# A change to a kernel

A Trainium2 kernel in raw Bass. Each change is traced through the code before it is run; then its result is given, and at the end why.

## The inputs

From the reference program:

~~~python
kernel_name = 'mk_gnn_ffn_d2_gnn_r16_b7a4e7'
~~~

The reference program's inputs, by name, type and shape:

~~~text
x: float32 [6250, 256]
src: int32 [100000]
dst: int32 [100000]
edge_attr_64: float32 [100000, 64]
L0_gnn_W_fc: float32 [256, 256]
L0_gnn_W_e: float32 [64, 256]
L0_gnn_attn_h: float32 [8, 32]
L0_gnn_attn_e: float32 [8, 32]
L0_gnn_attn_t: float32 [8, 32]
L0_gnn_bias: float32 [8, 32]
L0_ffn_sW1: float32 [256, 256]
L0_ffn_sb1: float32 [256]
L0_ffn_sW2: float32 [256, 128]
L0_ffn_sb2: float32 [128]
L0_ffn_sW3: float32 [128, 256]
L0_ffn_sb3: float32 [256]
L0_ffn_eW1: float32 [4, 256, 128]
L0_ffn_eb1: float32 [4, 128]
L0_ffn_eW2: float32 [4, 128, 64]
L0_ffn_eb2: float32 [4, 64]
L0_ffn_eW3: float32 [4, 64, 256]
L0_ffn_eb3: float32 [4, 256]
L0_ffn_gW: float32 [256, 4]
L0_ffn_gb: float32 [4]
L1_gnn_W_src: float32 [256, 256]
L1_gnn_gamma: float32 [256]
L1_gnn_beta: float32 [256]
L1_ffn_router_w: float32 [32, 256]
L1_ffn_router_b: float32 [32]
L1_ffn_W1: float32 [32, 256, 64]
L1_ffn_b1: float32 [32, 64]
L1_ffn_W2: float32 [32, 64, 256]
L1_ffn_b2: float32 [32, 256]
~~~

## The kernel

This version passes the check below. Parts that the changes do not touch are left out, as marked.

~~~python
from contextlib import ExitStack, contextmanager
import concourse.bass as bass
from concourse import mybir
fp32 = mybir.dt.float32
bf16 = mybir.dt.bfloat16
i32 = mybir.dt.int32
u32 = mybir.dt.uint32
ALU = mybir.AluOpType
ACT = mybir.ActivationFunctionType
AX = mybir.AxisListType
P = 125
N, E, D = 6250, 100000, 256
NT = N // P
# ... lines 14 to 18 left out
KD = D // 128
# ... lines 20 to 22 left out
NE, EH = 32, 64
HB = NE * EH // 128
NR = N + 2 + EP
RB = (N + 2 + 127) // 128
QB = 112
UT = 16
TL = (N + NE * 127) // 128
PW = D + 3
# ... lines 31 to 37 left out
ds = bass.ds
PARTS = (slice(0, 112), slice(112, P))
SL = 3
GS = 5
# ... lines 42 to 47 stand in the diff
def hold(eng, sem, value, pace):
    eng.wait_ge(sem, value)
    eng.sem_inc(pace, 1)
def rotate(eng, n, slots, first, rest):
# ... lines 52 to 76 left out
def program(nc, x, src, dst, edge_attr, W_fc, W_e, attn_h, attn_e, attn_t, bias, sW1, sb1, sW2, sb2, sW3, sb3,
            eW1, eb1, eW2, eb2, eW3, eb3, gW, gb, W_src, gamma, beta, router_w, router_b, W1, b1, W2, b2, out):
    ctx = ExitStack()
# ... lines 80 to 89 left out
    SORTD = dram("rows_by_expert", (TL * 128, PW))
    with ctx:
        def sb(stack, name, shape, dt=fp32):
            return stack.enter_context(nc.sbuf_tensor(name, shape, dt))
        def ps(stack, name, shape, dt=fp32):
            return stack.enter_context(nc.psum_tensor(name, shape, dt))
        current = []
        def sem(name):
            current[-1][1].append(current[-1][0].enter_context(nc.semaphore(name)))
            return current[-1][1][-1]
        def gather_sem(name):
            return ctx.enter_context(nc.semaphore(name))
# ... lines 102 to 112 left out
        def sems(name, n):
            return [sem(f"{name}{k}") for k in range(n)]
        sem.gather = lambda name, n=1: [gather_sem(f"{name}{k}") for k in range(n)]
        pace = {e: ctx.enter_context(nc.semaphore(f"pace_{e}")) for e in ("pe", "act", "dve", "pool", "sp")}
# ... lines 117 to 119 left out
        ident = sb(ctx, "ident", [128, 128])
        iota = sb(ctx, "iota", [128, 128])
        below = sb(ctx, "below", [128, 128])
        epsc = sb(ctx, "epsc", [128, 1])
        FIRSTI = sb(ctx, "FIRSTI", [128, NT], i32)
        IDI = sb(ctx, "IDI", [128, RB], i32)
# ... lines 126 to 133 left out
        GX = sb(ctx, "GX", [128, max(NT * D, SL * UT * (D + H0), RB * PW)])
        xm_in, bi_in = sem.gather("xm_in", len(XPARTS)), sem.gather("bias_in")[0]
        with ExitStack() as early:
# ... lines 137 to 140 left out
            with phase():
                constants(nc, sem, ident, iota, below, epsc, FIRSTI)
                front(nc, sb, ps, sem, sems, x, src, dst, edge_attr, W_fc, attn_h, attn_t, W_e, attn_e, GX, a_in, ident,
                      iota, below, epsc, FT, ETD, STARTD, PRED, CONTD, CONTP, RANKD, MEAN[0:P, :], RSTD[0:P, :], ST[0:P, :],
# ... lines 145 to 147 left out
            with phase():
                attend(nc, sb, ps, sem, sems, pace, FT, PRED, CONTU, WHOLE, GX, a_in, ident, iota, SRCT, RELT, GOES, BASEI, ACC,
                       F, ffn_weights(F, sW1, sb1, sW2, sb2, sW3, sb3, eW1, eb1, eW2, eb2, eW3, eb3, gW, gb), GE,
                       (x, IDI, xm_in, bias, F["BI"], bi_in), ST)
            with phase():
                gated_experts(nc, sb, ps, sem, sems, x, ACC, IDI, XND, F, xm_in, bi_in, GX, ST, MEAN, RSTD, ident, iota, epsc,
                              SORTD)
        ACC = sb(ctx, "ACC1", [128, KD * NR])
        WM = sb(ctx, "WMEAN", [128, KD, D])
        RWI = sb(ctx, "RWI", [128, KD, 128 + NE])
        ONEM = sb(ctx, "ONEM", [128, 128])
        RBB = sb(ctx, "RBB", [128, NE])
        LG = sb(ctx, "LGA", [128, RB, NE])
        with phase():
# ... lines 162 to 175 stand in the diff
        @block.gpsimd
        def _(pool):
            nc.gpsimd.memset(ident[:, :], 0.0).then_inc(set0, 1)
            nc.gpsimd.memset(below[:, :], 1.0).then_inc(set0, 1)
            nc.gpsimd.memset(epsc[:, :], EPS)
            nc.gpsimd.memset(FIRSTI[:, :], SKIP)
            nc.gpsimd.iota(iota[:, :], pattern=[[1, 128]], base=0, channel_multiplier=0,
                           allow_small_or_imprecise_dtypes=True)
            pool.wait_ge(set0, 2)
            nc.gpsimd.affine_select(out=ident[:, :], in_=ident[:, :], compare_op=ALU.not_equal, fill=1.0,
                                    base=0, pattern=[[-1, 128]], channel_multiplier=1)
            nc.gpsimd.affine_select(out=below[:, :], in_=below[:, :], compare_op=ALU.is_gt, fill=0.0,
                                    base=0, pattern=[[1, 128]], channel_multiplier=-1)
def row_stats(nc, ST, X, i, pitch=D):
    nc.vector.bn_stats(ST[:, ds(i * 6, 6)], X[:, ds(i * pitch, D)])
def block_of(GX, i, n=1):
    return GX[:, i * PW:(i + n) * PW].rearrange("p (m d) -> p m d", d=PW)[:, :, 0:D]
def width(g):
    return min(GT, RB - g * GT)
def front(nc, sb, ps, sem, sems, x, src, dst, edge_attr, W_fc, attn_h, attn_t, W_e, attn_e, GX, a_in, ident, iota, below,
# ... lines 196 to 199 left out
    WX = D + 2 * H0
# ... lines 201 to 207 left out
    with ExitStack() as s:
        X = GX[0:P, 0:NT * D]
        W = sb(s, "Wext", [128, KD, WX])
# ... lines 211 to 276 left out
        pT = ps(s, "pT", [128, 512])
# ... lines 278 to 281 left out
        pH = ps(s, "pH", [128, 512])
        pQ = ps(s, "pQ", [128, 512])
        idx_set, ld, q_in, w_in, we_in = sem("idx_set"), sem("dst_in"), sem("src_in"), sem("w_in"), sem("we_in")
        x_in = sems("x_in", NX)
# ... lines 286 to 291 left out
        f_ready, row_ready, stored = sem("f_ready"), sem("row_ready"), sems("row_stored", 2)
        e_in, e_T, e_copied = sems("attr_in", ER), sems("attr_T", 2), sems("attr_Tcopied", 2)
# ... lines 294 to 312 left out
        with nc.Block() as block:
            @block.sync
            def _(sp):
# ... lines 316 to 325 left out
                def load(c):
                    k, j = c % ER, c * (C * DE)
                    if c >= ER:
                        sp.wait_ge(e_T[1], c - ER + 1)
                    sp.dma_start(ebuf[k][0:112, :], ev[0:112, j:j + C * DE]).then_inc(e_in[k], 16)
                    sp.dma_start(ebuf[k][112:EF, :], ev[112:EF, j:j + C * DE]).then_inc(e_in[k], 16)
                    if c * C < EL:
                        sp.dma_start(ebuf[k][EF:EP, :], el[:, j:j + C * DE]).then_inc(e_in[k], 16)
                    else:
                        sp.sem_inc(e_in[k], 16)
# ... lines 336 to 341 left out
                sp.dma_start(W[:, :, 0:D], W_fc.rearrange("(k p) n -> p k n", p=128)).then_inc(w_in, 16)
                sp.dma_start(AH[:, :], attn_h.rearrange("h d -> (h d)").partition_broadcast(128)).then_inc(w_in, 16)
                sp.dma_start(AT[:, :], attn_t.rearrange("h d -> (h d)").partition_broadcast(128)).then_inc(w_in, 16)
# ... lines 345 to 347 left out
                sp.dma_start(AE[:, :], attn_e.rearrange("h d -> (h d)").partition_broadcast(128)).then_inc(we_in, 16)
# ... lines 349 to 358 left out
                sp.dma_start(DXI[1:EP, 0:1], dv[:, ES - 1:ES], allow_slow_non_contiguous=True).then_inc(ld, 16)
                sp.dma_start(DXI[0:EF - 1, ES + 1:ES + 2], dv[1:EF, 0:1], allow_slow_non_contiguous=True).then_inc(ld, 16)
# ... lines 361 to 416 left out
            def _(pe):
# ... lines 418 to 487 left out
                for c in range(NCH):
# ... lines 489 to 494 left out
                    if c == early + 2:
                        pe.wait_ge(rtot, 1)
                        nc.tensor.matmul(pT[:, 0:1], below[:, :], TOTR[:, :], start=True, stop=True).then_inc(rpre, 1)
                    if c == late:
                        for b in range(NQ):
# ... lines 500 to 503 left out
                            nc.tensor.transpose(pF[b % 2][:, 128:128 + QB], GQ[:, b, :], ident[0:QB, 0:QB]).then_inc(rq_T, 1)
# ... lines 505 to 508 left out
            def _(act):
                def copy_edges(c):
                    if c >= 2:
                        act.wait_ge(sc_ready, c - 1)
                    for h in range(2):
                        act.wait_ge(e_T[h], c + 1)
                        w = C // 4 * EP
                        nc.scalar.activation(eT[c % 2][:, h * w:(h + 1) * w], pE[h][:, 0:w], ACT.Copy).then_inc(e_copied[h], 1)
                def keep(c):
# ... lines 518 to 520 left out
                    nc.scalar.activation(V[:, c * C * H0:(c + 1) * C * H0], pS[:, 0:C * H0], ACT.Copy).then_inc(v_ready, 1)
                def root(q):
                    act.wait_ge(stats_done, q + 1)
                    a = slice(q * XC, (q + 1) * XC)
                    nc.scalar.activation(SD[:, a], MV[:, a, 1], ACT.Sqrt, bias=epsc[0:P, :]).then_inc(sd_done, 1)
                def copy_turned(g):
# ... lines 527 to 529 left out
                    nc.scalar.activation(xnT[g % 2][:, :], pT[:, 0:GT * KD * P], ACT.Copy).then_inc(xT_ready, 1)
# ... lines 531 to 558 left out
                def ranks(c):
# ... lines 560 to 563 left out
                    if c == 13:
                        act.wait_ge(rk_out, 16)
                        act.dma_start(RQ[:, :, :], rq).then_inc(rq_in, 16)
                        act.dma_start(BASEF[:, :], RANKD.rearrange("(o t p) -> o t p", o=1, p=EP)[:, :, 0],
                                      allow_slow_non_contiguous=True).then_inc(rq_in, 16)
                    if c == 14:
                        act.dma_start(NEXQ[QB - 1:QB, 0:NQ - 1], rq[0:1, 1:NQ, 0],
                                      allow_slow_non_contiguous=True).then_inc(rq_in, 16)
                        act.dma_start(NEXQ[0:QB - 1, :], rq[1:QB, :, 0], allow_slow_non_contiguous=True).then_inc(rq_in, 16)
                act.wait_ge(idx_set, 1)
                act.dma_start(SNI[0:P - 1, :], ds32[1:P, 0:1], allow_slow_non_contiguous=True).then_inc(dv_in, 16)
# ... lines 575 to 591 left out
            def _(dve):
# ... lines 593 to 599 left out
                dve.sem_inc(idx_set, 1)
# ... lines 601 to 684 left out
                dve.wait_ge(w_in, 48)
# ... lines 686 to 824 left out
def attend(nc, sb, ps, sem, sems, pace, FT, PRED, CONTU, WHOLE, GX, g_in, ident, iota, SRCT, RELT, GOES, BASEI, ACC,
           FFN, weights, GE, more, ST):
    NCH = ES // UT
    HT = UT // 2
    RW = D + H0
    with ExitStack() as s:
# ... lines 831 to 837 left out
        SC = sb(s, "SCT", [EP, H0, UT])
# ... lines 839 to 877 left out
        pre_in = sems("pre_in", SL)
        pre_free = sem("pre_free")
        e_ready, u_ready, v_ready, x_ready = sem("scores_T"), sem("scores_U"), sem("scores_less_max"), sem("scores_exp")
# ... lines 881 to 885 left out
        fc_ready, val_ready = sems("firsts_ready", 2), sems("firsts_done", 2)
        prod, pfree = sems("aprod", NBK), sems("abank_free", NBK)
# ... lines 888 to 893 left out
        x, IDI, xm_in, bias, BI, bi_in = more
        with nc.Block() as block:
            @block.gpsimd
            def _(pool):
# ... lines 898 to 915 left out
                for t in range(GF * UT, ES):
                    c, m = divmod(t, UT)
                    if t == GS * UT:
# ... lines 919 to 921 left out
                        nc.gpsimd.memset(PADT[:, PW - 1:PW], float(SKIP)).then_inc(fw_set, 1)
# ... lines 923 to 940 left out
            def _(sp):
                pv = PRED.rearrange("(t p) h -> p t h", p=EP)
                def load(c, k, i, more=True):
                    sp.wait_ge(pre_free, c + 1)
                    sp.dma_start(PRE[k][:, :, :], pv[:, ds(c * UT, UT), :]).then_inc(pre_in[k], 16)
# ... lines 946 to 953 left out
            def _(act):
                regs = [[act.alloc_register(f"abase{h}_{m}") for m in range(HT)] for h in range(2)]
# ... lines 956 to 978 left out
                def finish(h, n):
                    act.wait_ge(val_ready[h], n)
                    for j in range(HT):
                        r = act.snap(regs[h][j], min_val=0, max_val=N + 1)
                        nc.scalar.activation(acc[:, :, ds(r, 1)], VAL[h][:, :, j:j + 1], ACT.Copy)
# ... lines 984 to 1012 left out
            def _(pe):
# ... lines 1014 to 1026 left out
                    nc.tensor.matmul(pQ[:, 128:128 + UT], HSELT[:, :], R["be"][:, :], start=True, stop=True).then_inc(bu_ready, 1)
# ... lines 1028 to 1041 left out
                def rest(c, k, i, more):
# ... lines 1043 to 1055 left out
                    pe.sem_inc(hot_free, 1)
# ... lines 1057 to 1062 left out
            def _(dve):
# ... lines 1064 to 1072 left out
                dve.sem_inc(set_ready, 1)
# ... lines 1074 to 1081 left out
                def scores(c, k, i):
# ... lines 1083 to 1086 left out
                    dve.sem_inc(pre_free, 1)
# ... lines 1088 to 1107 left out
                def sums(c):
                    dve.wait_ge(x_ready, c + 1)
# ... lines 1110 to 1143 left out
                    nc.vector.tensor_tensor(R["sb"][:, :], ends_of(GQ), XA[:, 1, :], ALU.mult)
# ... lines 1145 to 1157 left out
                    nc.vector.tensor_tensor(R["be"][:, :], R["sb"][:, :], R["sn"][:, :], ALU.mult)
# ... lines 1159 to 1225 left out
def sum_segments(nc, sb, ps, sem, sems, pace, tag, TABLE, ident, iota, SRCT, RELT, BASEI, ACC, weight, W, GX, router_w,
                 router_b, RWI, ONEM, RBB, LG):
    K = 8
# ... lines 1229 to 1232 left out
    with ExitStack() as s:
# ... lines 1234 to 1240 left out
        xT = [sb(s, f"lxT{k}", [128, D]) for k in range(2)]
# ... lines 1242 to 1245 left out
        hot = sems(f"onehot_{tag}", 2)
        prod, pfree = sem(f"prod_{tag}"), sem(f"sum_bank_free_{tag}")
        w_in, rw_in = sem(f"mean_w_in_{tag}"), sem("router_w_in")
# ... lines 1249 to 1254 left out
        with nc.Block() as block:
            @block.sync
            def _(sp):
                sp.dma_start(RWN[:, :], router_w[:, :]).then_inc(rw_in, 16)
                sp.dma_start(RBB[:, :], router_b.partition_broadcast(128)).then_inc(w_in, 16)
                sp.dma_start(W[:, :, :], weight.rearrange("(k p) n -> p k n", p=128)).then_inc(w_in, 16)
                sp.wait_ge(w_in, 32)
# ... lines 1262 to 1321 left out
            def _(act):
                def turned(i):
# ... lines 1324 to 1326 left out
                    nc.scalar.activation(xT[i % 2][:, :], pX[:, 0:D], ACT.Copy).then_inc(xt_ready, 1)
# ... lines 1328 to 1344 left out
            def _(dve):
                nc.vector.memset(ONEM[:, :], 1.0).then_inc(ones_set, 1)
# ... lines 1347 to 1356 left out
                regs = [dve.alloc_register(f"base_{tag}{m}") for m in range(K)]
                acc = ACC[:, :].rearrange("p (c r) -> p c r", c=KD)
                def old_logits(i):
                    dve.wait_ge(l_ready, i + 1)
                    nc.vector.tensor_copy(LG[:, i, :], pL[:, 0:NE]).then_inc(l_read, 1)
# ... lines 1362 to 1406 left out
def gated_experts(nc, sb, ps, sem, sems, x, ACC, IDI, XND, F, x_in, bi_in, GX, ST, MEAN, RSTD, ident, iota, epsc, SORTD):
    NB = NG * EH2 // 128
    GW_ = GT * 128
# ... lines 1410 to 1425 left out
    with ExitStack() as s:
# ... lines 1427 to 1434 left out
        c_ready, r_ready, kc_ready, kr_ready = sem("rows_centred"), sem("rows_scaled"), sem("kept_centred"), sem("kept_scaled")
        cleared = sem("sorted_cleared")
        xn = [sb(s, f"fxn{k}", [128, D]) for k in range(GT)]
        xT = [sb(s, f"fxT{k}", [128, KD, GW_]) for k in range(2)]
# ... lines 1439 to 1450 left out
        pT = ps(s, "fpT", [128, 512])
# ... lines 1452 to 1454 left out
        pO = ps(s, "fpO", [128, 512])
        pY = ps(s, "fpY", [128, 512])
        xn_ready, t_ready, x_ready = sem("fxn_ready"), sem("fxT_psum"), sem("fxT_ready")
        l_ready, w_ready, wt_ready, wt_copied, wb_ready, ex_ready, gx_ready = (
            sem("glogits"), sem("gweights"), sem("gwT"), sem("gwT_copied"), sem("gw_spread"), sem("gexp"), sem("gexp_in"))
        e2_ready, e2w_ready, o_ready = sem("e2_ready"), sem("e2w_ready"), sem("fout")
        o_read, l_read = sem("fout_read"), sem("glogits_read")
        m_ready = sems("fmid", 3)
        m_read = sems("fmid_read", 3)
        NM = KD + 1 + NG + NB
        bank = [n % 3 for n in range(NM)]
        per = [bank.count(b) for b in range(3)]
        with nc.Block() as block:
            @block.sync
            def _(sp):
                sp.dma_start(SORTD.rearrange("(t p) c -> p t c", p=128),
                             PADT[:, :].unsqueeze(1).to_broadcast([128, TL, PW])).then_inc(cleared, 16)
                sp.wait_ge(cleared, 16)
            @block.gpsimd
            def _(pool):
                nc.gpsimd.memset(GX[:, SL * UT * (D + H0):RB * PW], 0.0).then_inc(x_pad, 1)
# ... lines 1476 to 1491 left out
            def _(dve):
# ... lines 1493 to 1517 left out
                def scale(r):
                    dve.wait_ge(r_ready, r + 1)
# ... lines 1520 to 1591 left out
                def added(g):
                    w = width(g)
                    dve.wait_ge(o_ready, g + 1)
                    v = block_of(GX, g * GT, w)
                    nc.vector.tensor_tensor(v, v, pO[:, 0:w * D].rearrange("p (m d) -> p m d", d=D), ALU.add).then_inc(o_read, 1)
# ... lines 1597 to 1646 left out
            def _(act):
                def normed(g, k):
                    w = width(g)
                    act.wait_ge(t_ready, g + 1)
                    nc.scalar.activation(xT[k][:, :, 0:w * 128].rearrange("p c (k q) -> p k c q", q=128),
                                         pT[:, 0:w * KD * 128].rearrange("p (k c q) -> p k c q", c=KD, q=128),
                                         ACT.Copy).then_inc(x_ready, 1)
# ... lines 1654 to 1661 left out
                def root(r):
                    act.wait_ge(c_ready, r + 1)
                    o = rows_of(*parts[r])
                    nc.scalar.activation(SD[0][:, o], MV[0][:, o, 1], ACT.Sqrt, bias=epsc[:, :]).then_inc(r_ready, 1)
                def kept(n):
                    act.wait_ge(kc_ready, n + 1)
                    i0, i1 = pieces[n]
                    nc.scalar.activation(SD[1][:, i0:i1], MV[1][:, i0:i1, 1], ACT.Sqrt, bias=epsc[:, :]).then_inc(kr_ready, 1)
# ... lines 1670 to 1686 left out
                def rest(g, k, more):
                    w = width(g) * 128
                    def mid(n, to, b):
                        act.wait_ge(m_ready[bank[n]], g * per[bank[n]] + n // 3 + 1)
                        nc.scalar.activation(to, pM[bank[n]][:, 0:w], ACT.Relu, bias=b).then_inc(m_read[bank[n]], 1)
# ... lines 1692 to 1702 left out
                    act.wait_ge(m_read[bank[NM - 1]], (g + 1) * per[bank[NM - 1]] + 1)
                    act.sem_inc(e2_ready, 1)
# ... lines 1705 to 1723 left out
            def _(pe):
                for b in range(3):
                    pe.sem_inc(m_read[b], 1)
                pe.sem_inc(o_read, 1)
                pe.sem_inc(l_read, 1)
                pe.sem_inc(wt_copied, 1)
# ... lines 1730 to 1745 left out
                def logits(g, k):
                    pe.wait_ge(x_ready, g + 1)
# ... lines 1748 to 1765 left out
                def rest(g, k, more):
                    wide, w = width(g), width(g) * 128
                    def mid(n, pairs):
                        pe.wait_ge(m_read[bank[n]], g * per[bank[n]] + n // 3 + 1)
                        for c, (one, v) in enumerate(pairs):
                            last = nc.tensor.matmul(pM[bank[n]][:, 0:w], one, v, start=(c == 0), stop=(c == len(pairs) - 1))
                        last.then_inc(m_ready[bank[n]], 1)
                    def halves(n, b):
                        pe.wait_ge(m_read[bank[n]], g * per[bank[n]] + n // 3 + 1)
# ... lines 1775 to 1777 left out
                        last.then_inc(m_ready[bank[n]], 1)
# ... lines 1779 to 1796 left out
                    for b in range(NB):
# ... lines 1798 to 1800 left out
                        if b < wide:
                            if b == 0:
                                pe.wait_ge(o_read, g + 1)
                            nc.tensor.matmul(pO[:, b * D:(b + 1) * D], wT[k][WROW:WROW + NG + 1, b * 128:(b + 1) * 128],
# ... lines 1805 to 1807 left out
                    pe.wait_ge(m_read[bank[KD + NG]], g * per[bank[KD + NG]] + (KD + NG) // 3 + 2)
                    for m in range(wide):
                        a = slice(m * 128, (m + 1) * 128)
                        nc.tensor.matmul(pO[:, m * D:(m + 1) * D], h2[:, a], S3[:, :], start=False, stop=False)
                    pe.wait_ge(e2w_ready, g + 1)
                    for m in range(wide):
                        a = slice(m * 128, (m + 1) * 128)
                        for b in range(NB):
                            last = nc.tensor.matmul(pO[:, m * D:(m + 1) * D], e2w[:, b, a], E3[:, b, :], start=False,
                                                    stop=(m == wide - 1 and b == NB - 1))
# ... lines 1818 to 1824 stand in the diff
    CH = 5
    FULL = RB * 128 / N
    ZC = ACC[:, :].rearrange("p (c n) -> p c n", c=KD)
    def blocks_of(q):
        return slice(q * CH * GT, min((q + 1) * CH * GT, RB))
    with ExitStack() as s:
# ... lines 1831 to 1833 left out
        SC = sb(s, "SC", [128, KD])
        SH = sb(s, "SH", [128, KD])
        MV = sb(s, "MVd", [128, RB, 2])
        SD = sb(s, "SDd", [128, RB])
        bank = [ps(s, f"mpT{k}", [128, 512]) for k in range(K)]
        pC = ps(s, "rpC", [128, 512])
        pZ = bank[0:2 * GT]
        nmr, w_in, m_in = sem("mean_over_sd"), sem("bn_w_in"), sem("expert_w_in")
        x_ready, a_ready, z_ready, t_ready, b_read = (sems("mxn_ready", K), sems("msum_ready", K), sems("mz_ready", K),
                                                      sems("mz_T", K), sems("mz_copied", K))
        agg, sq, scaled = sem("bn_agg"), sem("bn_sqrt"), sem("bn_scaled")
        with ExitStack() as one:
            BST = sb(one, "BST", [128, KD, RB, 6])
            NMR = sb(one, "NMR", [128, RB])
            RSR = sb(one, "RSR", [128, RB])
            xn = [sb(one, f"mxn{k}", [128, D]) for k in range(K)]
            z = [sb(one, f"mz{k}", [128, D]) for k in range(K)]
# ... lines 1851 to 1859 stand in the diff
                    dve.drain()
                    nc.vector.scalar_tensor_tensor(NMR[:, :], MEAN[:, 0:RB], -1.0, RSR[:, :], ALU.mult, ALU.mult).then_inc(nmr, 1)
                    def columns(i):
                        dve.wait_ge(b_read[i % K], i // K + 1)
# ... lines 1864 to 1866 left out
                    for i in range(RB):
                        m = i % K
                        dve.wait_ge(a_ready[m], i // K + 1)
                        dve.wait_ge(x_ready[m], i // K + 1)
                        nc.vector.scalar_tensor_tensor(z[m][:, :], bank[m][:, 0:D], RDQ[:, i:i + 1], xn[m][:, :], ALU.mult,
# ... lines 1872 to 1878 left out
                        nc.vector.bn_aggr(BMV[:, c, :], BST[:, c, :, :].rearrange("p g f -> p (g f)"))
                    dve.drain()
                    nc.vector.tensor_tensor(SH[:, :], BMV[:, :, 0], BMV[:, :, 0], ALU.mult)
                    dve.drain()
# ... lines 1883 to 1889 stand in the diff
                    nc.vector.tensor_tensor(SC[:, :], SC[:, :], GA[:, :], ALU.mult)
                    dve.drain()
                    nc.vector.scalar_tensor_tensor(SH[:, :], BMV[:, :, 0], FULL, SC[:, :], ALU.mult, ALU.mult)
                    dve.drain()
                    nc.vector.tensor_tensor(SH[:, :], BE[:, :], SH[:, :], ALU.subtract).then_inc(scaled, 1)
                @block.scalar
                def _(act):
                    act.wait_ge(nmr, 1)
                    def normed(i):
# ... lines 1899 to 1901 left out
                        nc.scalar.activation(xn[m][:, :], GX[:, i * PW:i * PW + D], ACT.Identity, bias=NMR[:, i:i + 1],
                                             scale=RSR[:, i:i + 1]).then_inc(x_ready[m], 1)
                    for i in range(K):
                        normed(i)
                    for i in range(RB):
                        m = i % K
                        act.wait_ge(t_ready[m], i // K + 1)
                        nc.scalar.activation(ZC[:, :, i * 128:(i + 1) * 128],
                                             bank[m][:, D:2 * D].rearrange("p (c q) -> p c q", c=KD), ACT.Copy).then_inc(b_read[m], 1)
# ... lines 1911 to 1913 left out
                    nc.scalar.activation(SC[:, :], SH[:, :], ACT.Sqrt, bias=epsc[:, :]).then_inc(sq, 1)
                @block.tensor
                def _(pe):
# ... lines 1917 to 1927 left out
                    for i in range(RB):
# ... lines 1929 to 1932 left out
                        for c in range(KD):
                            last = nc.tensor.transpose(bank[m][:, D + c * 128:D + (c + 1) * 128], z[m][:, c * 128:(c + 1) * 128],
                                                       ident[:, :])
# ... lines 1936 to 1949 left out
        TEF = sb(s, "TEF", [1, TL])
        TEG = sb(s, "TEG", [1, TL])
        put, pos_ready, id_set = sem.gather("tokens_sorted")[0], sem("positions"), sem("ids_set")
        zr_ready, zt_ready, x_kept, v_ready, sd_ready = (sem("zr_ready"), sem("zT_psum"), sem("rows_kept"), sem("var_ready"),
                                                         sem("sd_ready"))
        rs_ready, l_read = sem("rstd_ready"), sem("rlogits_read")
        def rows_psum(i):
            return pZ[i % (2 * GT)][:, 0:KD * (128 + NE)].rearrange("p (c q) -> p c q", c=KD)[:, :, 0:128]
        cnt_ready, pre_ready, pay_ready = sem("expert_counts"), sem("expert_prefix"), sem("payload_rows")
        XP = GX[:, 0:RB * PW].rearrange("p (m d) -> p m d", d=PW)
        with nc.Block() as block:
            @block.sync
            def _(sp):
                sp.wait_ge(zr_ready, NGR)
                n = 0
                for k in range(KD):
                    for q in range(4):
                        a = slice(q * NE // 4, (q + 1) * NE // 4)
                        sp.dma_start(M1[:, k, :].rearrange("p (e h) -> p e h", h=EH)[:, a, :],
                                     W1[a, k * 128:(k + 1) * 128, :].rearrange("e p h -> p e h")).then_inc(m_in, 16)
                        n += 16
                sp.dma_start(M2[0:EH, :, :], W2.rearrange("e h d -> h e d")).then_inc(m_in, 16)
                sp.dma_start(M2[EH:EH + 1, :, :], b2.rearrange("(o e) d -> o e d", o=1)).then_inc(m_in, 16)
                sp.wait_ge(m_in, n + 32)
            @block.gpsimd
            def _(pool):
                nc.gpsimd.iota(IDEC[:, :], pattern=[[-1, NE]], base=NE, channel_multiplier=0,
# ... lines 1977 to 1980 left out
                pool.wait_ge(pos_ready, 1)
                pool.wait_ge(pay_ready, 1)
                for i in range(RB):
                    pool.indirect_dma_start(SORTD[:, :], bass.IndirectOffsetOnAxis(ap=POSI[:, i:i + 1], axis=0),
                                            GX[:, i * PW:(i + 1) * PW], None, bounds_check=TL * 128 - 1, oob_is_err=False
                                            ).then_inc(put, 16)
            @block.scalar
            def _(act):
                def relu(g):
                    k, w = g % 2, width(g) * 128
                    if g >= 2:
                        act.wait_ge(zt_ready, g - 1)
                    for c in range(KD):
                        last = nc.scalar.activation(zr[k][:, c, 0:w], ZC[:, c, g * GW_:g * GW_ + w], ACT.Relu,
                                                    bias=SH[:, c:c + 1], scale=SC[:, c:c + 1])
                    last.then_inc(zr_ready, 1)
                def keep(g):
                    act.wait_ge(zt_ready, g + 1)
                    for i in range(g * GT, g * GT + width(g)):
                        last = nc.scalar.activation(GX[:, i * PW:i * PW + D].rearrange("p (c q) -> p c q", c=KD), rows_psum(i),
                                                    ACT.Copy)
                    last.then_inc(x_kept, 1)
                def roots(q):
                    o = blocks_of(q)
                    act.wait_ge(v_ready, min((q + 1) * CH, NGR))
                    nc.scalar.activation(SD[:, o], MV[:, o, 1], ACT.Sqrt, bias=epsc[:, :]).then_inc(sd_ready, 1)
# ... lines 2007 to 2016 left out
                nc.scalar.activation(XP[:, :, D], MV[:, :, 0], ACT.Copy)
                nc.scalar.activation(XP[:, :, D + 1], RSTD[:, 0:RB], ACT.Copy)
                nc.scalar.activation(XP[:, :, PW - 1], IDF[:, :], ACT.Copy).then_inc(pay_ready, 1)
            @block.tensor
            def _(pe):
                for g in range(NGR):
# ... lines 2023 to 2025 left out
                    for m in range(width(g)):
                        i = g * GT + m
                        to = pZ[i % (2 * GT)]
                        nc.tensor.matmul(to[:, 128:128 + NE], ident[:, :], LG[:, i, :], start=True, stop=False)
                        nc.tensor.matmul(rows_psum(i), ident[:, :], GX[:, i * PW:i * PW + D].rearrange("p (c q) -> p c q", c=KD),
                                         start=False, stop=False)
                        for c in range(KD):
                            last = nc.tensor.matmul(to[:, c * 128:c * 128 + 128 + NE], zr[g % 2][:, c, m * 128:(m + 1) * 128],
                                                    RWI[:, c, :], start=False, stop=(c == KD - 1))
                    last.then_inc(zt_ready, 1)
# ... lines 2036 to 2041 stand in the diff
                def choose(q):
                    o = blocks_of(q)
                    nb = o.stop - o.start
                    v, mx = LG[:, o, :], MX[:, o]
# ... lines 2046 to 2051 left out
                    nc.vector.tensor_tensor(v, v, RBB[:, :].unsqueeze(1).to_broadcast([128, nb, NE]), ALU.add)
# ... lines 2053 to 2112 left out
                nc.vector.tensor_tensor(POSI[:, :], POSF[:, :], SKIPF[:, :], ALU.add).then_inc(pos_ready, 1)
                HL = TL // 2
                ge = HOTE[0:1, :, :].rearrange("p e i -> p (e i)")[:, 0:HL * NE].rearrange("p (j e) -> p j e", e=NE)
                for q in range(2):
                    nc.vector.tensor_tensor(ge, iota[0:1, q * HL:(q + 1) * HL].unsqueeze(2).to_broadcast([1, HL, NE]),
                                            CTL[0:1, :].unsqueeze(1).to_broadcast([1, HL, NE]), ALU.is_ge)
                    dve.drain()
# ... lines 2120 to 2164 stand in the diff
                    pool.wait_ge(o_ready, j + 1)
                    pool.indirect_dma_start(out[:, :], bass.IndirectOffsetOnAxis(ap=ID[j % S][:, :], axis=0),
                                            O[j % S][:, :], None, bounds_check=N - 1, oob_is_err=False).then_inc(out_done[j % S], 16)
                for k in range(S):
# ... lines 2169 to 2175 stand in the diff
                    if j >= 2:
                        pe.wait_ge(x_ready, j - 1)
                    for c in range(KD):
                        last = nc.tensor.transpose(pT[j % 2][:, c * 128:(c + 1) * 128], xn[j % S][:, c * 128:(c + 1) * 128],
# ... lines 2180 to 2243 stand in the diff
                        dve.wait_ge(t_ready, j - S + 1)
# ... lines 2245 to 2273 stand in the diff
        "L1_gnn_gamma", "L1_gnn_beta", "L1_ffn_router_w", "L1_ffn_router_b", "L1_ffn_W1", "L1_ffn_b1", "L1_ffn_W2",
        "L1_ffn_b2"]
def kernel(**inputs):
    import numpy as _np
# ... lines 2278 to 2290 left out
~~~

## The check

Each version is built for the chip and then run in the instruction-level simulator with its race detector on. The run must end, and the outputs must be finite and agree with the reference within bounds. A version can fail by a data race, a semaphore race, a deadlock, NaN or inf, wrong values, a read of memory that it has not written, or a refusal by the build. The simulator fills memory that was never written with NaN and refuses most reads of bytes that still belong to an earlier tile.

## Change 1, to the kernel above

~~~diff
--- before.py
+++ after.py
@@ -42,6 +42,7 @@
 GF = 4
 XPARTS = ((0, 2), (2, 4), (4, 8), (8, 16), (16, 28), (28, RB))
 XEARLY = 8
+WARM = 3
 def arow(GX, GE, k, m):
     to, o = (GX, k) if k < SL else (GE, k - SL)
     return to[:, (o * UT + m) * (D + H0):(o * UT + m + 1) * (D + H0)]
@@ -162,14 +163,16 @@
             sum_segments(nc, sb, ps, sem, sems, pace, "b", XND, ident, iota, SRCT, RELT, BASEI, ACC, W_src, WM, GX, router_w,
                          router_b, RWI, ONEM, RBB, LG)
         POSI = sb(ctx, "POSI", [128, RB], i32)
+        B1T = sb(ctx, "B1T", [EH, NE])
+        TE0 = sb(ctx, "TE0", [1, TL], i32)
         TE1 = sb(ctx, "TE1", [1, TL], i32)
         TE2 = sb(ctx, "TE2", [1, TL], i32)
         M1 = ACC[:, 0:KD * NE * EH].rearrange("p (k n) -> p k n", k=KD)
         M2 = ACC[0:EH + 1, KD * NE * EH:KD * NE * EH + NE * D].rearrange("h (e d) -> h e d", d=D)
         with phase():
             put = mean_route(nc, sb, ps, sem, sems, ACC, WM, IDF, RDQ, REAL, SKIPF, gamma, beta, W1, W2, b2, M1, M2, GX, ST, MEAN, RSTD,
-                             ident, iota, below, epsc, RWI, ONEM, RBB, LG, POSI, TE1, TE2, SORTD)
-            expert_tiles(nc, sb, ps, sem, sems, SORTD, put, TE1, TE2, M1, b1, M2, ident, out)
+                             ident, iota, below, epsc, RWI, ONEM, RBB, LG, POSI, b1, B1T, TE0, TE1, TE2, SORTD)
+            expert_tiles(nc, sb, ps, sem, sems, SORTD, put, TE0, TE1, TE2, M1, B1T, M2, ident, out)
 def constants(nc, sem, ident, iota, below, epsc, FIRSTI):
     set0 = sem("const_set")
     with nc.Block() as block:
@@ -1818,7 +1821,7 @@
                     last.then_inc(o_ready, 1)
                 unrolled(NGR, 2, lambda c, k, i: first(c, k), lambda c, k, i, more: rest(c, k, more))
 def mean_route(nc, sb, ps, sem, sems, ACC, WM, IDF, RDQ, REAL, SKIPF, gamma, beta, W1, W2, b2, M1, M2, GX, ST, MEAN, RSTD, ident, iota,
-               below, epsc, RWI, ONEM, RBB, LG, POSI, TE1, TE2, SORTD):
+               below, epsc, RWI, ONEM, RBB, LG, POSI, b1, B1T, TE0, TE1, TE2, SORTD):
     K = 5
     GW_ = GT * 128
     NGR = (RB + GT - 1) // GT
@@ -1851,9 +1854,10 @@
             with nc.Block() as block:
                 @block.sync
                 def _(sp):
+                    sp.dma_start(B1T[:, :], b1.rearrange("e h -> h e"), allow_slow_non_contiguous=True).then_inc(w_in, 16)
                     sp.dma_start(GA[:, :], gamma.rearrange("(k p) -> p k", p=128), allow_slow_non_contiguous=True).then_inc(w_in, 16)
                     sp.dma_start(BE[:, :], beta.rearrange("(k p) -> p k", p=128), allow_slow_non_contiguous=True).then_inc(w_in, 16)
-                    sp.wait_ge(w_in, 32)
+                    sp.wait_ge(w_in, 48)
                 @block.vector
                 def _(dve):
                     nc.vector.tensor_tensor(RSR[:, :], RSTD[:, 0:RB], REAL[:, :], ALU.mult)
@@ -1883,7 +1887,7 @@
                     nc.vector.scalar_tensor_tensor(SH[:, :], SH[:, :], 1.0 - FULL, BMV[:, :, 1], ALU.mult, ALU.add)
                     dve.drain()
                     nc.vector.tensor_scalar(SH[:, :], SH[:, :], FULL, None, ALU.mult).then_inc(agg, 1)
-                    dve.wait_ge(w_in, 32)
+                    dve.wait_ge(w_in, 48)
                     dve.wait_ge(sq, 1)
                     nc.vector.reciprocal(SC[:, :], SC[:, :])
                     dve.drain()
@@ -2036,6 +2040,10 @@
                 pe.wait_ge(cnt_ready, 1)
                 nc.tensor.matmul(pC[:, 0:NE], below[:, :], CNT[:, :], start=True, stop=True)
                 nc.tensor.matmul(pC[:, NE:2 * NE], ONEM[:, :], CNT[:, :], start=True, stop=True).then_inc(pre_ready, 1)
+                for i in range(RB // 2, RB + 1):
+                    pe.wait_ge(put, 16 * i)
+                    for k in range(WARM):
+                        nc.tensor.matmul(bank[4][:, 0:D], ident[:, :], GX[:, 0:D], start=True, stop=True)
             @block.vector
             def _(dve):
                 nc.vector.memset(UNE[:, :], 1.0)
@@ -2120,45 +2128,43 @@
                     nc.vector.tensor_reduce(TEF[:, q * HL:(q + 1) * HL], ge, AX.X, ALU.add)
                     dve.drain()
                 nc.vector.tensor_scalar(TEG[:, :], TEF[:, :], float(NE - 1), float(EH), ALU.min, ALU.mult)
+                nc.vector.tensor_scalar(TE0[:, :], TEF[:, :], float(NE - 1), None, ALU.min)
                 dve.drain()
                 nc.vector.tensor_copy(TE1[:, :], TEG[:, :])
                 nc.vector.tensor_scalar(TEF[:, :], TEG[:, :], float(D // EH), None, ALU.mult)
                 dve.drain()
                 nc.vector.tensor_copy(TE2[:, :], TEF[:, :])
     return put
-def expert_tiles(nc, sb, ps, sem, sems, SORTD, put, TE1, TE2, M1, b1, M2, ident, out):
-    S = 4
+def expert_tiles(nc, sb, ps, sem, sems, SORTD, put, TE0, TE1, TE2, M1, B1T, M2, ident, out):
+    S = 6
+    W = 3
     TS = 16
     RG = 16
     with ExitStack() as s:
-        B1B = sb(s, "B1B", [128, NE * EH])
         T = [sb(s, f"sT{k}", [128, PW]) for k in range(TS)]
         ID = [sb(s, f"sID{k}", [128, 1], i32) for k in range(S)]
         xn = [sb(s, f"sxn{k}", [128, D]) for k in range(S)]
-        xT = [sb(s, f"sxT{k}", [128, KD * 128]) for k in range(2)]
-        h = [sb(s, f"sh{k}", [128, EH]) for k in range(2)]
-        hT = [sb(s, f"shT{k}", [EH + 1, 128]) for k in range(2)]
+        xT = [sb(s, f"sxT{k}", [128, KD * 128]) for k in range(W)]
+        WU = [sb(s, f"sWU{k}", [128, KD, EH]) for k in range(W)]
+        hT = [sb(s, f"shT{k}", [EH + 1, 128]) for k in range(W)]
         O = [sb(s, f"sO{k}", [128, D]) for k in range(S)]
         pT = [ps(s, f"spT{k}", [128, 512]) for k in range(2)]
-        pH = [ps(s, f"spH{k}", [128, 512]) for k in range(2)]
-        pR = [ps(s, f"spR{k}", [128, 512]) for k in range(2)]
-        pO = [ps(s, f"spO{k}", [128, 512]) for k in range(2)]
-        b_in, one_set = sem("b1_in"), sem("hT_ones")
+        pH = [ps(s, f"spH{k}", [128, 512]) for k in range(W)]
+        pO = [ps(s, f"spO{k}", [128, 512]) for k in range(W)]
+        one_set = sem("hT_ones")
         out_done = sem.gather("rows_out", S)
         t_in = sems("sorted_in", TS)
         xn_ready, t_ready, x_ready = sem("sxn_ready"), sem("sxT_psum"), sem("sxT_ready")
-        h_psum, h_ready, r_psum, r_ready = sem("sh_psum"), sem("sh_ready"), sem("shT_psum"), sem("shT_ready")
+        h_psum, h_ready = sem("shT_psum"), sem("shT_ready")
         o_psum, o_ready = sem("so_psum"), sem("so_ready")
         with nc.Block() as block:
             @block.sync
             def _(sp):
-                sp.dma_start(B1B[:, :], b1.rearrange("e h -> (e h)").partition_broadcast(128)).then_inc(b_in, 16)
                 sp.wait_ge(put, 16 * RB)
                 for j in range(TL):
                     if j >= TS:
                         sp.wait_ge(o_ready, j - TS + 1)
                     sp.dma_start(T[j % TS][:, :], SORTD[j * 128:(j + 1) * 128, :]).then_inc(t_in[j % TS], 16)
-                sp.wait_ge(b_in, 16)
             @block.gpsimd
             def _(pool):
                 for j in range(TL):
@@ -2169,7 +2175,6 @@
                     pool.wait_ge(out_done[k], 16 * ((TL - k + S - 1) // S))
             @block.tensor
             def _(pe):
-                regs1 = [pe.alloc_register(f"te1_{m}") for m in range(RG)]
                 regs2 = [pe.alloc_register(f"te2_{m}") for m in range(RG)]
                 def turn(j):
                     pe.wait_ge(xn_ready, j + 1)
@@ -2180,64 +2185,60 @@
                                                    ident[:, :])
                     last.then_inc(t_ready, 1)
                 def first_layer(j):
-                    if j % RG == 0:
-                        pe.load(regs1, TE1[0:1, j:j + RG])
-                    r = pe.snap(regs1[j % RG], min_val=0, max_val=(NE - 1) * EH)
                     pe.wait_ge(x_ready, j + 1)
-                    if j >= 2:
-                        pe.wait_ge(h_ready, j - 1)
+                    if j >= W:
+                        pe.wait_ge(h_ready, j - W + 1)
                     for c in range(KD):
-                        last = nc.tensor.matmul(pH[j % 2][:, 0:EH], xT[j % 2][:, c * 128:(c + 1) * 128], M1[:, c, ds(r, EH)],
-                                                start=(c == 0), stop=(c == KD - 1))
+                        last = nc.tensor.matmul(pH[j % W][0:EH, 0:128], WU[j % W][:, c, :],
+                                                xT[j % W][:, c * 128:(c + 1) * 128], start=(c == 0), stop=(c == KD - 1))
                     last.then_inc(h_psum, 1)
-                def turn_hidden(j):
-                    pe.wait_ge(h_ready, j + 1)
-                    if j >= 2:
-                        pe.wait_ge(r_ready, j - 1)
-                    nc.tensor.transpose(pR[j % 2][0:EH, 0:128], h[j % 2][:, :], ident[:, :]).then_inc(r_psum, 1)
                 def second_layer(j):
                     if j % RG == 0:
                         pe.load(regs2, TE2[0:1, j:j + RG])
                     r = pe.snap(regs2[j % RG], min_val=0, max_val=(NE - 1) * D)
-                    pe.wait_ge(r_ready, j + 1)
-                    if j >= 2:
-                        pe.wait_ge(o_ready, j - 1)
-                    nc.tensor.matmul(pO[j % 2][:, D:2 * D], xT[j % 2][:, 0:128], M1[:, 0, 0:D], start=True, stop=True)
-                    nc.tensor.matmul(pO[j % 2][:, 0:D], hT[j % 2][:, :],
-                                     M2[:, :, :].rearrange("h e d -> h (e d)")[:, ds(r, D)],
+                    pe.wait_ge(h_ready, j + 1)
+                    if j >= W:
+                        pe.wait_ge(o_ready, j - W + 1)
+                    nc.tensor.matmul(pO[j % W][:, 0:D], hT[j % W][:, :], M2[:, :, :].rearrange("h e d -> h (e d)")[:, ds(r, D)],
                                      start=True, stop=True).then_inc(o_psum, 1)
-                pe.wait_ge(one_set, 2)
-                for j in range(TL + 3):
+                pe.wait_ge(one_set, W)
+                for j in range(TL + 2):
                     if j < TL:
                         turn(j)
                     if 0 <= j - 1 < TL:
                         first_layer(j - 1)
                     if 0 <= j - 2 < TL:
-                        turn_hidden(j - 2)
-                    if 0 <= j - 3 < TL:
-                        second_layer(j - 3)
+                        second_layer(j - 2)
             @block.scalar
             def _(act):
-                for j in range(TL + 2):
+                regs = [act.alloc_register(f"tb1_{m}") for m in range(RG)]
+                regs1 = [act.alloc_register(f"te1_{m}") for m in range(RG)]
+                for j in range(TL + 1):
                     if j < TL:
+                        if j >= W:
+                            act.wait_ge(h_psum, j - W + 1)
+                        if j % RG == 0:
+                            act.load(regs1, TE1[0:1, j:j + RG])
+                        r = act.snap(regs1[j % RG], min_val=0, max_val=(NE - 1) * EH)
+                        nc.scalar.activation(WU[j % W][:, :, :], M1[:, :, ds(r, EH)], ACT.Copy)
                         act.wait_ge(t_ready, j + 1)
-                        if j >= 2:
-                            act.wait_ge(h_psum, j - 1)
-                        nc.scalar.activation(xT[j % 2][:, :], pT[j % 2][:, 0:KD * 128], ACT.Copy).then_inc(x_ready, 1)
-                    n = j - 2
+                        nc.scalar.activation(xT[j % W][:, :], pT[j % 2][:, 0:KD * 128], ACT.Copy).then_inc(x_ready, 1)
+                    n = j - 1
                     if 0 <= n < TL:
-                        act.wait_ge(r_psum, n + 1)
-                        if n >= 2:
-                            act.wait_ge(o_psum, n - 1)
+                        if n % RG == 0:
+                            act.load(regs, TE0[0:1, n:n + RG])
+                        e = act.snap(regs[n % RG], min_val=0, max_val=NE - 1)
+                        act.wait_ge(h_psum, n + 1)
+                        if n >= W:
+                            act.wait_ge(o_psum, n - W + 1)
                         else:
-                            act.wait_ge(one_set, 2)
-                        nc.scalar.activation(hT[n % 2][0:EH, :], pR[n % 2][0:EH, 0:128], ACT.Relu).then_inc(r_ready, 1)
+                            act.wait_ge(one_set, W)
+                        nc.scalar.activation(hT[n % W][0:EH, :], pH[n % W][0:EH, 0:128], ACT.Relu,
+                                             bias=B1T[:, ds(e, 1)]).then_inc(h_ready, 1)
             @block.vector
             def _(dve):
-                for k in range(2):
+                for k in range(W):
                     nc.vector.memset(hT[k][EH:EH + 1, :], 1.0).then_inc(one_set, 1)
-                regs = [dve.alloc_register(f"tb1_{m}") for m in range(RG)]
-                dve.wait_ge(b_in, 16)
                 def norm(j):
                     dve.wait_ge(t_in[j % TS], 16 * (j // TS + 1))
                     if j >= S:
@@ -2245,29 +2246,19 @@
                     v = T[j % TS]
                     nc.vector.tensor_scalar(xn[j % S][:, :], v[:, 0:D], v[:, D:D + 1], v[:, D + 1:D + 2],
                                             ALU.subtract, ALU.mult).then_inc(xn_ready, 1)
-                def hidden(j):
-                    if j % RG == 0:
-                        dve.load(regs, TE1[0:1, j:j + RG])
-                    r = dve.snap(regs[j % RG], min_val=0, max_val=(NE - 1) * EH)
-                    dve.wait_ge(h_psum, j + 1)
-                    if j >= 2:
-                        dve.wait_ge(r_psum, j - 1)
-                    nc.vector.tensor_tensor(h[j % 2][:, :], pH[j % 2][:, 0:EH], B1B[:, ds(r, EH)], ALU.add).then_inc(h_ready, 1)
                 def finish(j):
                     if j >= S:
                         dve.wait_ge(out_done[j % S], 16 * (j // S))
                     nc.vector.tensor_copy(ID[j % S][:, :], T[j % TS][:, PW - 1:PW])
                     dve.wait_ge(o_psum, j + 1)
-                    nc.vector.scalar_tensor_tensor(O[j % S][:, :], pO[j % 2][:, 0:D], 0.0, T[j % TS][:, 0:D],
+                    nc.vector.scalar_tensor_tensor(O[j % S][:, :], pO[j % W][:, 0:D], 0.0, T[j % TS][:, 0:D],
                                                    ALU.max, ALU.add).then_inc(o_ready, 1)
                 norm(0)
-                for j in range(TL + 3):
+                for j in range(TL + 2):
                     if j + 1 < TL:
                         norm(j + 1)
-                    if 0 <= j - 1 < TL:
-                        hidden(j - 1)
-                    if 0 <= j - 3 < TL:
-                        finish(j - 3)
+                    if 0 <= j - 2 < TL:
+                        finish(j - 2)
 _INS = ["x", "src", "dst", "edge_attr_64", "L0_gnn_W_fc", "L0_gnn_W_e", "L0_gnn_attn_h", "L0_gnn_attn_e", "L0_gnn_attn_t",
         "L0_gnn_bias", "L0_ffn_sW1", "L0_ffn_sb1", "L0_ffn_sW2", "L0_ffn_sb2", "L0_ffn_sW3", "L0_ffn_sb3", "L0_ffn_eW1",
         "L0_ffn_eb1", "L0_ffn_eW2", "L0_ffn_eb2", "L0_ffn_eW3", "L0_ffn_eb3", "L0_ffn_gW", "L0_ffn_gb", "L1_gnn_W_src",
~~~

### Trace

1. Hunks in order.
   - `WARM = 3` is a new constant.
   - `B1T` [64, 32] fp32 and `TE0` [1, TL] i32 join `ctx`, and both signatures change.
   - The `mean_route` first block gains a DMA of `b1` into `B1T` on `w_in`, and its waits go from 32 to 48.
   - PE in the second block gains a loop of waits on `put`, each followed by three matmuls into `bank[4]` from `GX[:, 0:D]`.
   - Vector gains a write of `TE0`.
   - `expert_tiles`: S goes 4 to 6, W = 3. `B1B`, `h`, `pR`, `b_in`, `r_psum` and `r_ready` go. `WU` is added. `pH` and `pO` have three banks. The first layer gives the transposed hidden directly. The bias moves into the ScalarE Relu.

2. Sizes. N = 6250 gives RB = 6379 // 128 = 49, and TL = (6250 + 4064) // 128 = 80. = 16 divides 80, so the last load of 16 entries ends at entry 80 and each stays inside `TE0`, `TE1` and `TE2`. PSUM in `expert_tiles` is 2 + 3 + 3 = 8 tiles of 2048 bytes, exactly eight banks. SBUF there per partition: minus 8192 (`B1B`), minus 512 (`h`), plus 1024 (`xT`), 1536 (`WU`), 512 (`hT`), 2048 (`xn`), 2048 (`O`) and 8 (`ID`), plus 448 for `B1T` and `TE0`. The net is a decrease. In `mean_route` growth is 448 bytes; its total cannot be formed.

3. `B1T`. Is it filled before it is read, under the right layout? The source is `b1.rearrange("e h -> h e")`, shape [64, 32], matching `[EH, NE]`. Three DMAs add 48 to `w_in`, and both `sp.wait_ge(w_in, 48)` and `dve.wait_ge(w_in, 48)` ask for the whole sum. The strided source means 2048 short runs, far under 65,535 per engine. ScalarE reads it two blocks later, after the Sync wait closed this block.

4. `TE0`. It is written from `TEF` with min 31, beside `TEG`. The next write of `TEF` follows a `dve.drain()`. Values are integers 0..31, and `act.snap(... max_val=NE - 1)` agrees. The reader is in the next block. Order and bounds hold.

5. First layer. `WU[j % W][:, c, :]` is [128, 64] stationary and `xT` slice c is [128, 128] moving, so the result is [64, 128] in `pH[j % W][0:EH, 0:128]`. The contraction is over the feature half c in both. The Relu adds `B1T[:, ds(e, 1)]`, one value per hidden unit on partitions 0..63, a legal pointer bias. This equals the former add, transpose and Relu. The ones row at partition 64 is still set by three memsets, and PE and ScalarE both wait for `one_set` 3.

6. `WU` and `xT` reuse. j = 0: ScalarE copies `M1` into `WU[0]`, waits `t_ready` 1, then copies `xT[0]` and increments `x_ready`. PE reads both after `x_ready` 1. The `WU` copy carries no increment of its own; is it covered? The later ACTIVATE's completion increments, and the Trainium skill (PSUM page) calls the ScalarE queue strict FIFO. The same engine's later completion is taken to cover the earlier write. j = 3 overwrites slot 0 after `h_psum` 1, when `first_layer(0)` is complete. j = 79 waits `h_psum` 77, thus `first_layer(76)`, slot 1, and 79 % 3 = 1.

7. Other slots. `pT[j % 2]`: `turn(j)` waits `x_ready` j - 1, so tile j - 2 has been copied. `pH`: PE j = 3 waits `h_ready` 1. `hT`: ScalarE n = 3 waits `o_psum` 1. `pO`: PE j = 3 waits `o_ready` 1. `xn`: j = 6 waits `t_ready` 1. `O` and `ID`: j = 6 waits `out_done[0]` 16, with one DMA in flight per semaphore. `T`: reload j = 16 waits `o_ready` 1, after `finish(0)`. Each overwrite has its wait.

8. Can the new pipeline stall? At ScalarE iteration j = 4: `h_psum` 2, `t_ready` 5, then n = 3 needs `h_psum` 4. PE order is `turn(4)`, `first_layer(3)`, `second_layer(2)`. `turn(4)` needs `x_ready` 3; `first_layer(3)` needs `x_ready` 4 and `h_ready` 1; both come from earlier ScalarE iterations. `second_layer(2)` needs `h_ready` 3, given in iteration 3. Vector does `norm(5)` (no slot wait) then `finish(2)`, needing `o_psum` 3. At the end, j = 80 on ScalarE handles n = 79, and PE j = 81 does `second_layer(79)`. No cycle appears.

9. Registers on ScalarE: 16 + 16 here, beside 2 * HT = 16 in `attend`. PE had 32 before. The limit is not printed and the Trainium skill does not say it; this stays a small risk.

10. The warm-up matmuls: operands. `bank` has K = 5 tiles. `pO[:, m * D ...]` in a 512-column tile with D = 256 makes GT = 2, so `pZ = bank[0:4]` and `bank[4]` is free of row work in the printed lines of this block. Its earlier readers belong to the block before. `GX[:, 0:D]` was last written by ScalarE's `keep(0)`, and Pool waits `pay_ready`, incremented by a later ScalarE instruction, before any scatter. A put increment therefore orders these reads after the writes, and the scatters only read `GX`. No data race is found.

11. The warm-up waits. Pool runs `for i in range(RB)` and issues 49 indirect DMAs, each `.then_inc(put, 16)`, with no wait between them. PE waits `pe.wait_ge(put, 16 * i)` for i = 24, 25, ..., 49. At i = 24 the value is 384. Which increments can meet it? The Trainium skill (DMA page) says each of 16 engines posts its own +1, and that with several DMAs in flight on one semaphore a later DMA's early completions can fill the count of an earlier one. So 384 can be made of 23 whole DMAs and pieces of the 24th, 25th and 26th. The wait is met by different sets of increments on different schedules. Only i = 49, value 784, asks for the total.

12. Does any printed line pin it? Pool has no wait on `put` between issues, so nothing limits the DMAs in flight. The old wait was `sp.wait_ge(put, 16 * RB)`, the full sum. Elsewhere in the printed code, partial progress uses a semaphore per slot: `t_in`, `out_done`, `x_in`, `e_in`. That the warm matmuls' result is discarded does not remove the ambiguity of the wait. This matches a semaphore race.

13. Weighing. Dataflow, layout, slots and shapes of the rewritten expert loop hold up. The one fault is the 25 partial waits on `put`, with 49 unordered DMAs incrementing it; it is present on every schedule as soon as PE reaches i = 24, before `expert_tiles` begins. It depends on the detector not treating one Pool queue's completions as ordered. The forecast is a semaphore race at `pe.wait_ge(put, 16 * i)`.

Verdict before the run: it fails with a semaphore race (chance of passing: 30 in 100).

### Result

The version failed with a semaphore race.

~~~text
SemaphoreRace: PE (I-49495) waits for semaphore $213 tokens_sorted0 >= 384, which can be met by Pool (I-48937) (incremented it to 16), Pool (I-48940) (incremented it to 32), Pool (I-48943) (incremented it to 48), Pool (I-48946) (incremented it to 64), Pool (I-48949) (incremented it to 80), Pool (I-48952) (incremented it to 96), Pool (I-48955) (incremented it to 112), Pool (I-48958) (incremented it to 128), Pool (I-48961) (incremented it to 144), Pool (I-48964) (incremented it to 160), Pool (I-48967) (incremented it to 176), Pool (I-48970) (incremented it to 192), Pool (I-48973) (incremented it to 208), Pool (I-48976) (incremented it to 224), Pool (I-48979) (incremented it to 240), Pool (I-48982) (incremented it to 256), Pool (I-48985) (incremented it to 272), Pool (I-48988) (incremented it to 288), Pool (I-48991) (incremented it to 304), Pool (I-48994) (incremented it to 320), Pool (I-48
~~~

## Trying a fix

Steps 11 and 12 found it: PE's wait for `tokens_sorted0 >= 384` is `put` at i = 24, and the cut message lists Pool's scatters as ways to meet it. Warm-up needs a count of issued scatters, ordered on Pool; `pay_ready` can carry it without another semaphore or stalled scatters.

~~~diff
--- before.py
+++ after.py
@@ -1989,4 +1989,5 @@
                                             GX[:, i * PW:(i + 1) * PW], None, bounds_check=TL * 128 - 1, oob_is_err=False
                                             ).then_inc(put, 16)
+                    pool.sem_inc(pay_ready, 1)
             @block.scalar
             def _(act):
@@ -2042,5 +2043,5 @@
                 nc.tensor.matmul(pC[:, NE:2 * NE], ONEM[:, :], CNT[:, :], start=True, stop=True).then_inc(pre_ready, 1)
                 for i in range(RB // 2, RB + 1):
-                    pe.wait_ge(put, 16 * i)
+                    pe.wait_ge(pay_ready, i + 1)
                     for k in range(WARM):
                         nc.tensor.matmul(bank[4][:, 0:D], ident[:, :], GX[:, 0:D], start=True, stop=True)
~~~

ScalarE's increment makes `pay_ready` 1; Pool waits for it, then adds 49 in program order, ending at 50. PE's waits for 25 to 50 are each met by one ordered set, and still follow the writes of `GX`. `put` keeps only its full wait for 784. The warm-up now follows issue, not completion. A left-out user of `pay_ready`, or a second fault in `expert_tiles` that the race hid, is the remaining risk. Chance of passing: 82 in 100.

The patched version passed the check.

The pass confirms that the check accepts waits on Pool's ordered `sem_inc`, and that the race hid no later fault that the check finds; the patched version was not run on a chip. It cures the fault: the warm-up keeps its 26 waits, now on `pay_ready`, and all 49 scatters stay, without added waits between them. It gives up pacing by completed scatters: even PE's last wait, before for all 784 of `put`, no longer holds until the scatters have landed. `pay_ready` now also counts issues, and whether a left-out line uses it was a guess.

## Why change 1 failed

The rule for DMA increments on one semaphore is that those which a wait does not count must be ordered after the wait, or after the increments that it counts. Scatters in flight meet neither condition: the Trainium skill's DMA page says that each of the 16 engines posts its own +1. Before the change, `sp.wait_ge(put, 16 * RB)` asked for the full total, so it left no increment uncounted.

On a chip the ambiguous wait would only shift when the warm matmuls start. Their product in `bank[4]` is not read in the printed lines, and `expert_tiles` reads `SORTD` after the full wait.

The trace in hindsight. The forecast was right, for the right cause. Steps 11 and 12 decided it, with the partial waits and the absence of a Pool wait on `put`; step 13's 25 partial waits (i = 24 to 48) recount correctly. Step 13's doubt, whether one Pool queue's completions count as ordered, is settled by the message: they do not.

The patched version's pass shows that the check accepts the rewritten expert loop, including step 9's registers and step 6's uncounted `WU` copy, which rested on an inference from the FIFO queue. Step 10 inferred GT = 2 from an operand shape, as its definition is left out. Steps 10 and 12 already held what makes an early pass harmless to the data: any `put` increment follows the writes of `GX[:, 0:D]`, the scatters only read it, and the warm product is discarded.

To carry over. When a change adds a wait on a semaphore that several DMAs increment, check that each increment it does not count is ordered after the wait, or after the increments that it counts. Where all the DMAs may be in flight together, only a wait for the full total meets this. If only the pace of issue matters, the wait can count the issuing engine's own `sem_inc` instead.
